# A change to a kernel

A Trainium2 kernel in Tile for eight cores. Each change is traced through the code before it is run; then its result is given, and at the end why.

## The inputs

From the reference program:

~~~python
kernel_name = 'mk_adj_resnorm_d4_adj_r2_e7fe7d'
~~~

The reference program's inputs, by name, type and shape, before any split over the cores:

~~~text
x: bfloat16 [2048, 256]
adj: bfloat16 [2048, 2048]
L0_gnn_W_sa: bfloat16 [256, 256]
L0_gnn_a_sa: bfloat16 [1, 512]
L0_gnn_W_gcnb: bfloat16 [256, 256]
L0_gnn_b_gcnb: bfloat16 [256]
L0_gnn_Wa: bfloat16 [1, 512]
L0_gnn_ba: bfloat16 [1]
L0_gnn_Wb: bfloat16 [1, 512]
L0_gnn_bb: bfloat16 [1]
L1_gnn_W: bfloat16 [8, 256, 32]
L1_gnn_b: bfloat16 [8, 32]
L2_gnn_W: bfloat16 [256, 256]
L2_gnn_b: bfloat16 [256]
L3_gnn_W: bfloat16 [256, 256]
L3_gnn_b: bfloat16 [256]
~~~

## The kernel

This version passes the check below.

~~~python
from concourse import bass, mybir
from concourse.masks import make_identity
BF = mybir.dt.bfloat16
F32 = mybir.dt.float32
ALU = mybir.AluOpType
ACT = mybir.ActivationFunctionType
ENG = mybir.EngineType
C8 = ("core_a", "core_b", "hbm")
EPS = 1e-5
CC = 0.01 / 0.99
def input_shard_spec():
    return {"x": (C8, None), "adj": (C8, None)}
def kernel(tc, ins, outs):
    nc = tc.nc
    ins = {k: v[:] for k, v in ins.items()}
    out = outs[0]
    groups = [list(range(8))]
    with tc.sbuf_pool(name="sb", bufs=1) as sb, tc.psum_pool(name="ps", bufs=1) as ps:
        def S(shape, dt, name, **kw):
            return sb.tile(shape, dt, name=name, **kw)
        xg0 = [S([128, 8, 256], BF, f"xg0_{t}") for t in range(2)]
        srg = S([128, 8, 4], F32, "srg")
        xg = [[S([128, 8, 256], BF, f"xg_{l}_{t}") for t in range(2)] for l in range(4)]
        sg = [[S([128, 8, 1], F32, f"sg_{l}_{t}") for t in range(2)] for l in range(3)]
        shared = [a[:] for p in sg for a in p] + [a[:] for a in xg0] + [srg[:]] + [a[:] for p in xg for a in p]
        ones = S([128, 128], BF, "ones")
        nc.vector.memset(ones[:], 1.0)
        nc.scalar.preload_act_table_set("exp_and_others")
        epst = S([128, 1], F32, "epst")
        nc.vector.memset(epst[:], EPS)
        dge = S([128, 1], F32, "dge")
        nc.vector.memset(dge[:], 1e-8)
        mhalf = S([128, 1], F32, "mhalf")
        nc.vector.memset(mhalf[:], -0.5)
        x_own = S([128, 2, 256], BF, "x_own")
        nc.sync.dma_start(out=x_own[:], in_=ins["x"].rearrange("(t p) d -> p t d", p=128))
        wsa = S([128, 2, 256], BF, "wsa")
        nc.sync.dma_start(out=wsa[:], in_=ins["L0_gnn_W_sa"].rearrange("(h p) e -> p h e", p=128))
        a_row = S([1, 512], BF, "a_row")
        nc.scalar.dma_start(out=a_row[:], in_=ins["L0_gnn_a_sa"])
        wrow = S([8, 128], BF, "wrow")
        adjn = [S([128, 2, 512], BF, f"adjn{g}") for g in range(4)]
        adj_v = ins["adj"].rearrange("(t p) m -> p t m", p=128)
        def adj_ld(eng, g):
            eng.dma_start(out=adjn[g][:], in_=adj_v[:, :, g * 512 : (g + 1) * 512])
        adj_ld(nc.sync, 0)
        adj_ld(nc.sync, 1)
        adj_ld(nc.sync, 2)
        bab = S([128, 2], BF, "bab")
        babf = S([128, 2], F32, "babf")
        wg = S([128, 2, 258], BF, "wg")
        bg = S([1, 256], BF, "bg")
        w1 = S([128, 2, 256], BF, "w1")
        w2n = S([128, 2, 256], BF, "w2n")
        w3n = S([128, 2, 256], BF, "w3n")
        b1 = S([128, 256], BF, "b1")
        b2 = S([128, 256], BF, "b2")
        b3 = S([128, 256], BF, "b3")
        ident = S([128, 128], BF, "ident")
        make_identity(nc, ident[:])
        EN = {ENG.PE, ENG.DVE, ENG.Activation, ENG.Pool, ENG.SP}
        with tc.collective(replica_groups=groups, shared_outs=shared, sems=17) as cc, tc.manual_schedule(engines=EN):
            sems = list(cc.sems)
            def bcast(i, dst, src, pat):
                inc = cc.remote_dma_broadcast_einops(dst, src, remote_sem=sems[i], repeat=pat)
                cc.wait_inc(sems[i], inc, acquire=[dst])
            dmy = ps.tile([128, 512], F32, name="dmy", tag="dmy", bufs=1)
            def warm(n):
                for _ in range(n):
                    nc.tensor.matmul(dmy[:], lhsT=ones[:, 0:128], rhs=ones[:, 0:1].to_broadcast([128, 512]), start=True, stop=True, skip_group_check=True)
            def PT(shape, dt, name, tag, bufs):
                return ps.tile(shape, dt, name=name, tag=tag, bufs=bufs)
            aT = S([128, 16, 256], BF, "aT")
            tps = []
            def adj_t(g):
                tp = PT([128, 4, 256], BF, "tp", "tp", 2)
                tps.append(tp)
                for j in range(4):
                    for t in range(2):
                        nc.tensor.transpose(tp[:, j, t * 128 : (t + 1) * 128], adjn[g][:, t, j * 128 : (j + 1) * 128], ident[:])
            def adj_c(eng, g):
                (nc.scalar.copy if eng else nc.vector.tensor_copy)(aT[:, g * 4 : g * 4 + 4, :], tps[g][:])
            warm(5)
            a_ps = PT([128, 512], F32, "a_ps", "y", 2)
            nc.tensor.matmul(a_ps[:], lhsT=ones[0:1, 0:128], rhs=a_row[:], start=True, stop=True)
            xT_ps = PT([128, 2, 256], BF, "xT_ps", "acc", 2)
            for t in range(2):
                for h in range(2):
                    nc.tensor.transpose(xT_ps[:, h, t * 128 : (t + 1) * 128], x_own[:, t, h * 128 : (h + 1) * 128], ident[:])
            xT = S([128, 2, 256], BF, "xT")
            nc.scalar.copy(xT[:], xT_ps[:])
            bcast(1, xg0[0][:], x_own[:, 0, :], "R p d -> S p R d")
            vf = S([128, 2, 2], F32, "vf")
            junk = S([128, 256], F32, "junk")
            vc = S([128, 2, 1], BF, "vc")
            vl = S([128, 2, 128], BF, "vl")
            def vec(s):
                for h in range(2):
                    nc.vector.scalar_tensor_tensor(
                        out=junk[:], in0=wsa[:, h, :], scalar=1.0, in1=a_ps[:, (1 - s) * 256 : (2 - s) * 256],
                        op0=ALU.mult, op1=ALU.mult, accum_out=vf[:, h, s : s + 1],
                    )
            vec(0)
            nc.vector.tensor_copy(vc[:], vf[:, :, 0:1])
            warm(2)
            sr_ps = PT([128, 2], F32, "sr_ps", "y", 2)
            k = 0
            for t in range(2):
                for h in range(2):
                    nc.tensor.matmul(sr_ps[:, t : t + 1], lhsT=xT[:, h, t * 128 : (t + 1) * 128], rhs=vc[:, h, :], start=(k == 0), stop=(k == 3), skip_group_check=True)
                    k += 1
            sr = S([128, 2, 2], F32, "sr")
            nc.scalar.activation(sr[:, 1, :], sr_ps[:], ACT.Exp, scale=-0.01)
            adj_ld(nc.scalar, 3)
            nc.vector.tensor_scalar(sr[:, 0, :], sr_ps[:], -1.0, None, op0=ALU.mult)
            bcast(0, srg[:], sr[:].rearrange("p a t -> p (a t)"), "R p f -> S p R f")
            bcast(2, xg0[1][:], x_own[:, 1, :], "R p d -> S p R d")
            nc.gpsimd.memset(wrow[0:1, 0:1], 0.0)
            nc.sync.dma_start(out=wrow[0:4, :], in_=ins["L0_gnn_Wa"].rearrange("o (k p) -> (o k) p", p=128))
            nc.sync.dma_start(out=wrow[4:8, :], in_=ins["L0_gnn_Wb"].rearrange("o (k p) -> (o k) p", p=128))
            nc.sync.dma_start(out=wg[:, :, 0:256], in_=ins["L0_gnn_W_gcnb"].rearrange("(h p) e -> p h e", p=128))
            nc.sync.dma_start(out=bg[:], in_=ins["L0_gnn_b_gcnb"].unsqueeze(0))
            nc.sync.dma_start(out=bab[:, 0:1], in_=ins["L0_gnn_ba"].partition_broadcast(128))
            nc.sync.dma_start(out=bab[:, 1:2], in_=ins["L0_gnn_bb"].partition_broadcast(128))
            for h in range(2):
                nc.sync.dma_start(out=w1[:, h].rearrange("p (h e) -> p h e", h=8), in_=ins["L1_gnn_W"].rearrange("h (k p) e -> k p h e", p=128)[h])
            nc.sync.dma_start(out=b1[:], in_=ins["L1_gnn_b"].rearrange("h e -> (h e)").partition_broadcast(128))
            nc.sync.dma_start(out=w2n[:], in_=ins["L2_gnn_W"].rearrange("(h p) e -> p h e", p=128))
            nc.sync.dma_start(out=w3n[:], in_=ins["L3_gnn_W"].rearrange("(h p) e -> p h e", p=128))
            nc.sync.dma_start(out=b2[:], in_=ins["L2_gnn_b"].partition_broadcast(128))
            nc.sync.dma_start(out=b3[:], in_=ins["L3_gnn_b"].partition_broadcast(128))
            vec(1)
            for h in range(2):
                nc.vector.tensor_scalar(vl[:, h, :], ones[:, 0:128], vf[:, h, 1:2], None, op0=ALU.mult)
            adj_t(0)
            adj_t(1)
            adj_c(1, 0)
            adj_c(0, 1)
            sl_ps = PT([128, 256], F32, "sl_ps", "sl", 1)
            for h in range(2):
                nc.tensor.matmul(sl_ps[:], lhsT=vl[:, h, :], rhs=xT[:, h, :], start=(h == 0), stop=(h == 1))
            accA = [PT([128, 264], F32, f"accA{t}", "acc", 2) for t in range(2)]
            lhs0 = lambda kk: xg0[kk // 8][:, kk % 8, :]
            def mm(acc, lhs, rhsT, t, ks, first, last):
                for i, (kk, c) in enumerate(ks):
                    for h in range(2):
                        nc.tensor.matmul(
                            acc[:, h * 128 : (h + 1) * 128], lhsT=lhs(kk)[:, h * 128 : (h + 1) * 128], rhs=rhsT[:, c, t * 128 : (t + 1) * 128],
                            start=(first and i == 0 and h == 0), stop=(last and i == len(ks) - 1 and h == 1), skip_group_check=True,
                        )
            KS = [[(t2 * 8 + r, r * 2 + t2) for r in range(8)] for t2 in range(2)]
            warm(1)
            adj_t(2)
            adj_c(0, 2)
            for t in range(2):
                mm(accA[t], lhs0, aT, t, KS[0][:4], True, False)
            vx = S([128, 2, 3], BF, "vx")
            tab = S([128, 2, 2], F32, "tab")
            epn = S([128, 2], F32, "epn")
            eT = S([128, 16, 256], BF, "eT")
            qm = S([128, 16, 256], BF, "qm")
            ex = S([128, 16, 256], BF, "ex")
            def e_exp(g):
                for kk in range(g * 4, g * 4 + 4):
                    nc.scalar.activation(ex[:, kk, :], sl_ps[:], ACT.Exp, scale=-0.99, bias=srg[:, kk // 2, kk % 2 : kk % 2 + 1])
            def e_qm(g):
                for kk in range(g * 4, g * 4 + 4):
                    nc.vector.tensor_scalar(qm[:, kk, :], aT[:, kk, :], 0.0, srg[:, kk // 2, 2 + kk % 2 : 3 + kk % 2], op0=ALU.not_equal, op1=ALU.mult)
            def e_min(g):
                a, b = g * 4, g * 4 + 4
                nc.vector.tensor_tensor(eT[:, a:b, :], ex[:, a:b, :], qm[:, a:b, :], op=ALU.min)
            for g in range(4):
                e_exp(g)
            e_qm(0)
            e_qm(1)
            def evac(eng, acc, name):
                s = S([128, 256], BF, name, tag="accs", bufs=4)
                if eng == 0:
                    nc.vector.tensor_copy(s[:], acc[:, 0:256])
                else:
                    nc.scalar.copy(s[:], acc[:, 0:256])
                return s
            KN = [(t2 * 8 + r, r * 2 + t2) for r in range(8) for t2 in range(2)]
            for t in range(2):
                mm(accA[t], lhs0, aT, t, KS[0][4:6], False, False)
            adj_t(3)
            adj_c(0, 3)
            e_min(0)
            wr_ps = PT([128, 8], BF, "wr_ps", "y", 2)
            nc.tensor.transpose(wr_ps[:], wrow[:], ident[0:8, 0:8])
            wrs = S([128, 8], BF, "wrs")
            nc.vector.tensor_copy(wrs[:], wr_ps[:])
            wv = wrs[:].rearrange("p (w k) -> p k w", w=2)
            for h in range(2):
                nc.gpsimd.tensor_copy(vx[:, h, 0:2], wv[:, 2 + h])
                nc.gpsimd.tensor_copy(wg[:, h, 256:258], wv[:, h])
            nc.gpsimd.tensor_copy(vx[:, :, 2:3], vf[:, :, 1:2])
            nc.gpsimd.tensor_copy(babf[:], bab[:])
            e_qm(2)
            e_min(1)
            for t in range(2):
                mm(accA[t], lhs0, aT, t, KS[1][:6], False, False)
            for t in range(2):
                mm(accA[t], lhs0, aT, t, KS[0][6:] + KS[1][6:], False, True)
            sm_ps = PT([128, 2, 3], F32, "sm_ps", "y", 2)
            k = 0
            for t in range(2):
                for h in range(2):
                    nc.tensor.matmul(sm_ps[:, t, :], lhsT=xT[:, h, t * 128 : (t + 1) * 128], rhs=vx[:, h, :], start=(k == 0), stop=(k == 3), skip_group_check=True)
                    k += 1
            sA = [evac(t, accA[t], f"sA{t}") for t in range(2)]
            e_qm(3)
            e_min(2)
            nc.vector.tensor_tensor(tab[:], sm_ps[:, :, 0:2], babf[:].unsqueeze(1).to_broadcast([128, 2, 2]), op=ALU.add)
            e_min(3)
            nc.scalar.activation(epn[:], sm_ps[:, :, 2], ACT.Exp, scale=0.01)
            nc.gpsimd.tensor_scalar(epn[:], epn[:], EPS, None, op0=ALU.mult)
            tb = S([128, 2, 256], F32, "tb")
            att = S([128, 2, 2], F32, "att")
            cst = S([128, 2, 2], F32, "cst")
            yb = [None, None]
            def post_a(t):
                yb[t] = PT([128, 258], F32, f"yb{t}", "y", 2)
                for h in range(2):
                    nc.tensor.matmul(yb[t][:], lhsT=sA[t][:, h * 128 : (h + 1) * 128], rhs=wg[:, h, :], start=(h == 0), stop=False, skip_group_check=True)
                nc.tensor.matmul(yb[t][:, 0:256], lhsT=ones[0:1, 0:128], rhs=bg[:], start=False, stop=True, skip_group_check=True)
                nc.vector.tensor_tensor(cst[:, t, :], yb[t][:, 256:258], tab[:, t, :], op=ALU.add)
                nc.scalar.activation(att[:, t, :], cst[:, t, :], ACT.Tanh, scale=0.5)
                nc.vector.tensor_scalar(cst[:, t, :], att[:, t, :], 0.5, 0.5, op0=ALU.mult, op1=ALU.add)
                nc.scalar.activation(tb[:, t, :], yb[t][:, 0:256], ACT.Copy, scale=cst[:, t, 1:2])
            accE = [PT([128, 264], F32, f"accE{t}", "acc", 2) for t in range(2)]
            mm(accE[0], lhs0, eT, 0, KN[:8], True, False)
            post_a(0)
            post_a(1)
            mm(accE[0], lhs0, eT, 0, KN[8:], False, True)
            sE = [None, None]
            sE[0] = evac(1, accE[0], "sE0")
            dn_ps = PT([128, 2], F32, "dn_ps", "tp", 2)
            ca = S([128, 2], F32, "ca")
            def den(t):
                for kk, c in KN:
                    nc.tensor.matmul(dn_ps[:, t : t + 1], lhsT=eT[:, c, t * 128 : (t + 1) * 128], rhs=ones[:, 0:1], start=(t == 0 and c == 0), stop=(t == 1 and c == 15), skip_group_check=True)
                nc.vector.tensor_tensor(ca[:, t : t + 1], dn_ps[:, t : t + 1], epn[:, t : t + 1], op=ALU.add)
                nc.vector.reciprocal(ca[:, t : t + 1], ca[:, t : t + 1])
                nc.vector.tensor_tensor(ca[:, t : t + 1], ca[:, t : t + 1], cst[:, t, 0:1], op=ALU.mult)
            den(0)
            ya = [None, None]
            z = [S([128, 256], F32, f"z{t}") for t in range(2)]
            th = [S([128, 256], F32, f"th{t}") for t in range(2)]
            u0 = [S([128, 256], BF, f"u0_{t}") for t in range(2)]
            def send(l, t, u):
                bcast(3 + 2 * l + t, xg[l][t][:], u[:], "R p d -> S p R d")
            def send_s(l, t, sc):
                bcast(11 + 2 * l + t, sg[l][t][:], sc[:], "R p f -> S p R f")
            onesd = S([128, 128], BF, "onesd")
            nc.gpsimd.memset(onesd[:], -1.0 / 256)
            w1c = S([128, 2, 256], BF, "w1c")
            wTr = S([128, 2, 2, 256], BF, "wTr")
            wT = [S([128, 2, 256], BF, f"wT{i}") for i in range(2)]
            def w_t():
                wp = PT([128, 2, 2, 256], BF, "wp", "sl", 1)
                for i, wn in enumerate((w2n, w3n)):
                    for oh in range(2):
                        for ih in range(2):
                            nc.tensor.transpose(wp[:, i, ih, oh * 128 : (oh + 1) * 128], wn[:, oh, ih * 128 : (ih + 1) * 128], ident[:])
                return wp
            dst_wc = []
            def center(src, dst, tag, bufs):
                wc = PT([128, 2, 256], F32, "wc", tag, bufs)
                dst_wc.append((dst, wc))
                for h in range(2):
                    nc.tensor.matmul(wc[:, h, :], lhsT=ident[:], rhs=src(h), start=(h == 0), stop=False, skip_group_check=True)
                    for h2 in range(2):
                        nc.tensor.matmul(wc[:, h, :], lhsT=onesd[:], rhs=src(h2), start=False, stop=(h == 1 and h2 == 1), skip_group_check=True)
            lnd = S([128, 2], F32, "lnd")
            lpd = S([128, 2], F32, "lpd")
            sqd = S([128, 2], F32, "sqd")
            epd = S([128, 2], F32, "epd")
            deg = S([128, 2], F32, "deg")
            def post_e(t):
                ya[t] = PT([128, 256], F32, f"ya{t}", "y", 2)
                for h in range(2):
                    nc.tensor.matmul(ya[t][:], lhsT=sE[t][:, h * 128 : (h + 1) * 128], rhs=wsa[:, h, :], start=(h == 0), stop=(h == 1))
                nc.vector.scalar_tensor_tensor(out=z[t][:], in0=ya[t][:], scalar=ca[:, t : t + 1], in1=tb[:, t, :], op0=ALU.mult, op1=ALU.add)
                nc.scalar.activation(th[t][:], z[t][:], ACT.Tanh, scale=0.5)
            def ln0(t):
                nc.vector.scalar_tensor_tensor(out=u0[t][:], in0=th[t][:], scalar=0.5, in1=x_own[:, t, :], op0=ALU.mult, op1=ALU.add)
                send(0, t, u0[t])
            mv = [[S([128, 2], F32, f"mv{l}_{t}") for t in range(2)] for l in range(4)]
            rs = [[S([128, 1], F32, f"rs{l}_{t}") for t in range(2)] for l in range(4)]
            def stats(l, t, src):
                st = S([128, 6], F32, f"st{l}_{t}")
                nc.vector.bn_stats(st[:], src)
                nc.vector.bn_aggr(mv[l][t][:], st[:])
            def rstd0(t):
                vv = S([128, 1], F32, f"vv{t}")
                nc.vector.tensor_scalar(vv[:], mv[0][t][:, 1:2], EPS, None, op0=ALU.add)
                nc.gpsimd.tensor_tensor(rs[0][t][:], vv[:], mhalf[:], op=ALU.pow)
                send_s(0, t, rs[0][t])
            def degrees():
                dg_ps = PT([128, 2], F32, "dg_ps", "sl", 1)
                for t in range(2):
                    for kk in range(16):
                        nc.tensor.matmul(
                            dg_ps[:, t : t + 1], lhsT=aT[:, kk, t * 128 : (t + 1) * 128], rhs=ones[:, 0:1],
                            start=(t == 0 and kk == 0), stop=(t == 1 and kk == 15), skip_group_check=True,
                        )
                nc.vector.tensor_copy(deg[:], dg_ps[:])
                nc.vector.tensor_scalar(epd[:], deg[:], 1e-8, EPS, op0=ALU.add, op1=ALU.mult)
            def deg_log():
                nc.scalar.activation(lpd[:], deg[:], ACT.Ln, bias=dge[:])
                nc.vector.tensor_scalar(lpd[:], lpd[:], 0.5, None, op0=ALU.mult)
                nc.vector.tensor_scalar(lnd[:], lpd[:], -1.0, None, op0=ALU.mult)
                nc.scalar.activation(sqd[:], lpd[:], ACT.Exp)
            wp = w_t()
            post_e(0)
            for i in range(2):
                nc.scalar.copy(wTr[:, i], wp[:, i])
            mm(accE[1], lhs0, eT, 1, KN, True, True)
            ln0(0)
            sE[1] = evac(1, accE[1], "sE1")
            stats(0, 0, u0[0][:])
            rstd0(0)
            den(1)
            post_e(1)
            ln0(1)
            nc.scalar.preload_act_table_set("natural_log_exp_and_others")
            stats(0, 1, u0[1][:])
            rstd0(1)
            center(lambda h: w1[:, h, :], w1c, "tp", 2)
            center(lambda h: wTr[:, 0, h, :], wT[0], "sl", 1)
            dg_ps = PT([128, 2], F32, "dg_ps", "tp", 2)
            for t in range(2):
                for kk in range(16):
                    nc.tensor.matmul(
                        dg_ps[:, t : t + 1], lhsT=aT[:, kk, t * 128 : (t + 1) * 128], rhs=ones[:, 0:1],
                        start=(t == 0 and kk == 0), stop=(t == 1 and kk == 15), skip_group_check=True,
                    )
            def deg_log():
                nc.vector.tensor_copy(deg[:], dg_ps[:])
                nc.vector.tensor_scalar(epd[:], deg[:], 1e-8, EPS, op0=ALU.add, op1=ALU.mult)
                nc.scalar.activation(lpd[:], deg[:], ACT.Ln, bias=dge[:])
                nc.vector.tensor_scalar(lpd[:], lpd[:], 0.5, None, op0=ALU.mult)
                nc.vector.tensor_scalar(lnd[:], lpd[:], -1.0, None, op0=ALU.mult)
                nc.scalar.activation(sqd[:], lpd[:], ACT.Exp)
            aS = [S([128, 8, 256], BF, f"aS{t}") for t in range(2)]
            bb = [[b1, b1], [S([128, 256], F32, f"bb2_{t}") for t in range(2)], [S([128, 256], F32, f"bb3_{t}") for t in range(2)]]
            def scale_a(l, t):
                for r in range(8):
                    if r % 4 == 3:
                        nc.scalar.activation(aS[t][:, r, :], aT[:, 2 * r + t, :], ACT.Copy, scale=sg[l - 1][t][:, r, :])
                    else:
                        nc.vector.tensor_scalar(aS[t][:, r, :], aT[:, 2 * r + t, :], sg[l - 1][t][:, r, :], None, op0=ALU.mult)
            def resid(l, t, u, sc):
                tmp = S([128, 256], F32, f"tmp{l}_{t}")
                rr = S([128, 256], BF, f"r{l}_{t}")
                nc.vector.tensor_scalar(tmp[:], u[:], mv[l - 1][t][:, 0:1], sc[:], op0=ALU.subtract, op1=ALU.mult)
                nc.gpsimd.tensor_tensor(rr[:], tmp[:], bb[l - 1][t][:], op=ALU.add)
                return rr
            uu, rsl = u0, rs[0]
            for l in range(1, 4):
                cur = xg[l - 1]
                y = [PT([128, 256], F32, f"yy{l}_{t}", "y", 2) for t in range(2)]
                acc = [PT([128, 264], F32, f"acc{l}_{t}", "acc", 2) for t in range(2)]
                def mml(n, t, ra, rb, first, last):
                    for r in range(ra, rb):
                        for h in range(2):
                            nc.tensor.matmul(
                                acc[n][:, h * 128 : (h + 1) * 128], lhsT=cur[t][:, r, h * 128 : (h + 1) * 128], rhs=aS[t][:, r, n * 128 : (n + 1) * 128],
                                start=(first and r == ra and h == 0), stop=(last and r == rb - 1 and h == 1), skip_group_check=True,
                            )
                rr = [None, None]
                if l > 1:
                    rr[0] = resid(l, 0, uu[0], rsl[0])
                scale_a(l, 0)
                if l == 1:
                    rr[0] = resid(l, 0, uu[0], rsl[0])
                    for dst, wc in dst_wc:
                        nc.scalar.copy(dst[:], wc[:])
                rr[1] = resid(l, 1, uu[1], rsl[1])
                scale_a(l, 1)
                if l == 1:
                    deg_log()
                    for t in range(2):
                        nc.gpsimd.tensor_scalar(bb[1][t][:], b2[:], deg[:, t : t + 1], None, op0=ALU.mult)
                        nc.gpsimd.tensor_scalar(bb[2][t][:], b3[:], sqd[:, t : t + 1], None, op0=ALU.mult)
                if l == 2:
                    nc.scalar.copy(dst_wc[2][0][:], dst_wc[2][1][:])
                mml(0, 0, 0, 8, True, False)
                mml(1, 0, 0, 4, True, False)
                mml(0, 1, 0, 8, False, True)
                s0 = evac(1, acc[0], f"s{l}_0")
                mml(1, 0, 4, 8, False, False)
                def wmm(t, s):
                    nc.tensor.matmul(y[t][:], lhsT=ident[:], rhs=rr[t][:], start=True, stop=False, skip_group_check=True)
                    for h in range(2):
                        rhs = w1c[:, h, :] if l == 1 else wT[l - 2][:, h, :]
                        nc.tensor.matmul(y[t][:], lhsT=s[:, h * 128 : (h + 1) * 128], rhs=rhs, start=False, stop=(h == 1), skip_group_check=True)
                wmm(0, s0)
                mml(1, 1, 0, 8, False, True)
                lv = [S([128, 1], F32, f"lv{l}_{t}") for t in range(2)]
                un = [S([128, 256], BF, f"u{l}_{t}") for t in range(2)]
                rq = [S([128, 1], F32, f"rq{t}") for t in range(2)] if l == 2 else rs[l]
                def ev(t):
                    nc.scalar.copy(un[t][:], y[t][:])
                    send(l, t, un[t])
                def rstd(t):
                    nc.scalar.activation(lv[t][:], mv[l][t][:, 1:2], ACT.Ln, bias=epst[:] if l < 3 else epd[:, t : t + 1])
                    nc.scalar.activation(rs[l][t][:], lv[t][:], ACT.Exp, scale=-0.5, bias=lnd[:, t : t + 1] if l == 2 else 0.0)
                    if l < 3:
                        send_s(l, t, rs[l][t])
                    if l == 2:
                        nc.scalar.activation(rq[t][:], lv[t][:], ACT.Exp, scale=-0.5, bias=lpd[:, t : t + 1])
                def fin(t):
                    nc.vector.tensor_scalar(un[t][:], y[t][:], mv[l][t][:, 0:1], rs[l][t][:], op0=ALU.subtract, op1=ALU.mult)
                    send(l, t, un[t])
                if l < 3:
                    ev(0)
                    stats(l, 0, un[0][:])
                    s1 = evac(0, acc[1], f"s{l}_1")
                    wmm(1, s1)
                    rstd(0)
                    ev(1)
                    stats(l, 1, un[1][:])
                    rstd(1)
                    if l == 1:
                        center(lambda h: wTr[:, 1, h, :], wT[1], "tp", 2)
                    warm(5 if l == 2 else 2)
                else:
                    stats(l, 0, y[0][:])
                    rstd(0)
                    s1 = evac(1, acc[1], f"s{l}_1")
                    wmm(1, s1)
                    fin(0)
                    stats(l, 1, y[1][:])
                    rstd(1)
                    fin(1)
                uu, rsl = un, rq
        ov = out.rearrange("(r t p) d -> t p r d", t=2, p=128)
        for t in range(2):
            nc.gpsimd.dma_start(out=ov[t], in_=xg[3][t][:])
~~~

## The check

Each version is built for the chip and then run in the instruction-level simulator with its race detector on. The run must end, and the outputs must be finite and agree with the reference within bounds. A version can fail by a data race, a semaphore race, a deadlock, NaN or inf, wrong values, a read of memory that it has not written, or a refusal by the build. The simulator fills memory that was never written with NaN and refuses most reads of bytes that still belong to an earlier tile. Tile gives a tile its slot at its first write; tiles of one tag take their slots in the order in which the code first writes them, while other ready work may be reordered; a deadlock over slots is found when the kernel is built.

## Change 1, to the kernel above

~~~diff
--- before.py
+++ after.py
@@ -80,7 +80,7 @@
                         nc.tensor.transpose(tp[:, j, t * 128 : (t + 1) * 128], adjn[g][:, t, j * 128 : (j + 1) * 128], ident[:])
             def adj_c(eng, g):
                 (nc.scalar.copy if eng else nc.vector.tensor_copy)(aT[:, g * 4 : g * 4 + 4, :], tps[g][:])
-            warm(5)
+            warm(4)
             a_ps = PT([128, 512], F32, "a_ps", "y", 2)
             nc.tensor.matmul(a_ps[:], lhsT=ones[0:1, 0:128], rhs=a_row[:], start=True, stop=True)
             xT_ps = PT([128, 2, 256], BF, "xT_ps", "acc", 2)
@@ -111,8 +111,8 @@
                     k += 1
             sr = S([128, 2, 2], F32, "sr")
             nc.scalar.activation(sr[:, 1, :], sr_ps[:], ACT.Exp, scale=-0.01)
+            nc.scalar.activation(sr[:, 0, :], sr_ps[:], ACT.Copy, scale=-1.0)
             adj_ld(nc.scalar, 3)
-            nc.vector.tensor_scalar(sr[:, 0, :], sr_ps[:], -1.0, None, op0=ALU.mult)
             bcast(0, srg[:], sr[:].rearrange("p a t -> p (a t)"), "R p f -> S p R f")
             bcast(2, xg0[1][:], x_own[:, 1, :], "R p d -> S p R d")
             nc.gpsimd.memset(wrow[0:1, 0:1], 0.0)
@@ -149,11 +149,18 @@
                             start=(first and i == 0 and h == 0), stop=(last and i == len(ks) - 1 and h == 1), skip_group_check=True,
                         )
             KS = [[(t2 * 8 + r, r * 2 + t2) for r in range(8)] for t2 in range(2)]
-            warm(1)
+            for t in range(2):
+                mm(accA[t], lhs0, aT, t, KS[0][:4], True, False)
             adj_t(2)
-            adj_c(0, 2)
-            for t in range(2):
-                mm(accA[t], lhs0, aT, t, KS[0][:4], True, False)
+            for t in range(2):
+                mm(accA[t], lhs0, aT, t, KS[1][:4], False, False)
+            adj_t(3)
+            wr_ps = PT([128, 8], BF, "wr_ps", "y", 2)
+            nc.tensor.transpose(wr_ps[:], wrow[:], ident[0:8, 0:8])
+            for t in range(2):
+                mm(accA[t], lhs0, aT, t, KS[0][4:6] + KS[1][4:6], False, False)
+            for t in range(2):
+                mm(accA[t], lhs0, aT, t, KS[0][6:] + KS[1][6:], False, True)
             vx = S([128, 2, 3], BF, "vx")
             tab = S([128, 2, 2], F32, "tab")
             epn = S([128, 2], F32, "epn")
@@ -173,6 +180,11 @@
                 e_exp(g)
             e_qm(0)
             e_qm(1)
+            adj_c(0, 2)
+            e_qm(2)
+            adj_c(0, 3)
+            e_min(1)
+            e_min(0)
             def evac(eng, acc, name):
                 s = S([128, 256], BF, name, tag="accs", bufs=4)
                 if eng == 0:
@@ -181,13 +193,6 @@
                     nc.scalar.copy(s[:], acc[:, 0:256])
                 return s
             KN = [(t2 * 8 + r, r * 2 + t2) for r in range(8) for t2 in range(2)]
-            for t in range(2):
-                mm(accA[t], lhs0, aT, t, KS[0][4:6], False, False)
-            adj_t(3)
-            adj_c(0, 3)
-            e_min(0)
-            wr_ps = PT([128, 8], BF, "wr_ps", "y", 2)
-            nc.tensor.transpose(wr_ps[:], wrow[:], ident[0:8, 0:8])
             wrs = S([128, 8], BF, "wrs")
             nc.vector.tensor_copy(wrs[:], wr_ps[:])
             wv = wrs[:].rearrange("p (w k) -> p k w", w=2)
@@ -196,12 +201,6 @@
                 nc.gpsimd.tensor_copy(wg[:, h, 256:258], wv[:, h])
             nc.gpsimd.tensor_copy(vx[:, :, 2:3], vf[:, :, 1:2])
             nc.gpsimd.tensor_copy(babf[:], bab[:])
-            e_qm(2)
-            e_min(1)
-            for t in range(2):
-                mm(accA[t], lhs0, aT, t, KS[1][:6], False, False)
-            for t in range(2):
-                mm(accA[t], lhs0, aT, t, KS[0][6:] + KS[1][6:], False, True)
             sm_ps = PT([128, 2, 3], F32, "sm_ps", "y", 2)
             k = 0
             for t in range(2):
@@ -288,12 +287,25 @@
                 send(0, t, u0[t])
             mv = [[S([128, 2], F32, f"mv{l}_{t}") for t in range(2)] for l in range(4)]
             rs = [[S([128, 1], F32, f"rs{l}_{t}") for t in range(2)] for l in range(4)]
+            aS = [S([128, 8, 256], BF, f"aS{t}") for t in range(2)]
+            def sc1(l, t, r):
+                if r % 4 == 3:
+                    nc.scalar.activation(aS[t][:, r, :], aT[:, 2 * r + t, :], ACT.Copy, scale=sg[l - 1][t][:, r, :])
+                else:
+                    nc.vector.tensor_scalar(aS[t][:, r, :], aT[:, 2 * r + t, :], sg[l - 1][t][:, r, :], None, op0=ALU.mult)
+            def scale_a(l, t, ra, rb):
+                for r in range(ra, rb):
+                    sc1(l, t, r)
             def stats(l, t, src):
                 st = S([128, 6], F32, f"st{l}_{t}")
                 nc.vector.bn_stats(st[:], src)
+                if l == 0 and t == 1:
+                    sc1(1, 0, 0)
                 nc.vector.bn_aggr(mv[l][t][:], st[:])
             def rstd0(t):
                 vv = S([128, 1], F32, f"vv{t}")
+                if t == 1:
+                    sc1(1, 0, 1)
                 nc.vector.tensor_scalar(vv[:], mv[0][t][:, 1:2], EPS, None, op0=ALU.add)
                 nc.gpsimd.tensor_tensor(rs[0][t][:], vv[:], mhalf[:], op=ALU.pow)
                 send_s(0, t, rs[0][t])
@@ -316,12 +328,13 @@
             post_e(0)
             for i in range(2):
                 nc.scalar.copy(wTr[:, i], wp[:, i])
-            mm(accE[1], lhs0, eT, 1, KN, True, True)
+            mm(accE[1], lhs0, eT, 1, KN[:8], True, False)
+            den(1)
+            mm(accE[1], lhs0, eT, 1, KN[8:], False, True)
             ln0(0)
             sE[1] = evac(1, accE[1], "sE1")
             stats(0, 0, u0[0][:])
             rstd0(0)
-            den(1)
             post_e(1)
             ln0(1)
             nc.scalar.preload_act_table_set("natural_log_exp_and_others")
@@ -343,14 +356,7 @@
                 nc.vector.tensor_scalar(lpd[:], lpd[:], 0.5, None, op0=ALU.mult)
                 nc.vector.tensor_scalar(lnd[:], lpd[:], -1.0, None, op0=ALU.mult)
                 nc.scalar.activation(sqd[:], lpd[:], ACT.Exp)
-            aS = [S([128, 8, 256], BF, f"aS{t}") for t in range(2)]
             bb = [[b1, b1], [S([128, 256], F32, f"bb2_{t}") for t in range(2)], [S([128, 256], F32, f"bb3_{t}") for t in range(2)]]
-            def scale_a(l, t):
-                for r in range(8):
-                    if r % 4 == 3:
-                        nc.scalar.activation(aS[t][:, r, :], aT[:, 2 * r + t, :], ACT.Copy, scale=sg[l - 1][t][:, r, :])
-                    else:
-                        nc.vector.tensor_scalar(aS[t][:, r, :], aT[:, 2 * r + t, :], sg[l - 1][t][:, r, :], None, op0=ALU.mult)
             def resid(l, t, u, sc):
                 tmp = S([128, 256], F32, f"tmp{l}_{t}")
                 rr = S([128, 256], BF, f"r{l}_{t}")
@@ -371,14 +377,15 @@
                             )
                 rr = [None, None]
                 if l > 1:
+                    scale_a(l, 0, 0, 2)
                     rr[0] = resid(l, 0, uu[0], rsl[0])
-                scale_a(l, 0)
+                scale_a(l, 0, 2, 8)
                 if l == 1:
                     rr[0] = resid(l, 0, uu[0], rsl[0])
                     for dst, wc in dst_wc:
                         nc.scalar.copy(dst[:], wc[:])
                 rr[1] = resid(l, 1, uu[1], rsl[1])
-                scale_a(l, 1)
+                scale_a(l, 1, 0, 8)
                 if l == 1:
                     deg_log()
                     for t in range(2):
~~~

### Trace

1. The diff, hunk by hunk.
- `warm(5)` becomes `warm(4)`: one fewer matmul into `dmy`, tag "dmy".
- `sr[:, 0, :]` is now written by `nc.scalar.activation(..., ACT.Copy, scale=-1.0)` from `sr_ps` instead of by VectorE, before `adj_ld(nc.scalar, 3)`.
- The PE block after `KS`: `warm(1)` and the early `adj_c(0, 2)` leave. The new order is mm `KS[0][:4]`, `adj_t(2)`, mm `KS[1][:4]`, `adj_t(3)`, the `wr_ps` transpose, mm `KS[0][4:6] + KS[1][4:6]`, mm `KS[0][6:] + KS[1][6:]`. It touches `aT`, `accA`, tags "tp", "acc" and "y".
- After `e_qm(1)`: `adj_c(0, 2)`, `e_qm(2)`, `adj_c(0, 3)`, `e_min(1)`, `e_min(0)` are inserted.
- Two later blocks lose the copies, transposes and matmuls that moved up.
- `aS`, `sc1` and a four-argument `scale_a` move up; `stats(0,1)` and `rstd0(1)` call `sc1(1,0,0)` and `sc1(1,0,1)`.
- `den(1)` moves between the halves of `accE[1]`.
- The old `aS` and `scale_a` are removed, and the layer loop's calls take ranges.

2. `warm(4)`: each matmul into `dmy` has `start=True, stop=True`, and nothing reads `dmy`. The count carries no data.

3. `sr`: is the ScalarE write legal and complete? `sr_ps` is `[128, 2]` F32 in PSUM, which ScalarE may read, and `sr[:, 0, :]` is `[128, 2]` F32 in SBUF. Column pair 1 is the `Exp` line just above. Both precede `bcast(0, srg[:], sr[:]...)`, so the four floats sent have writers. The value is still minus `sr_ps`.

4. Slots of "tp", two buffers. `adj_t(0)` and `adj_t(1)` fill them; `adj_c(1, 0)` on ScalarE and `adj_c(0, 1)` on VectorE are written before `sl_ps`. `adj_t(2)` needs the release of `tps[0]` or `tps[1]`, and `adj_t(3)` that of the other. Both releasing copies come earlier, and neither depends on the moved matmuls, so no slot cycle forms here.

5. Slots of "y": `a_ps`, `sr_ps`, `wr_ps`, `sm_ps`. `wr_ps` takes the slot of `a_ps`, whose last reader is `vec(1)`, printed before `adj_t(0)`, or that of `sr_ps`, read by the two activations. `sm_ps` takes the other. The transpose of `wrow` follows its memset and both of its DMAs in the code.

6. Now the bytes of `aT` that the moved matmuls read. `KS[t2]` holds `(t2*8 + r, r*2 + t2)`, and the second number is the `aT` row `c`. `adj_c(eng, g)` writes `aT[:, g*4 : g*4+4, :]`.
- First call, `KS[0][:4]`: c = 0, 2, 4, 6. These lie in groups 0 and 1, written by `adj_c(1, 0)` and `adj_c(0, 1)`.
- Next, `KS[1][:4]`: c = 1, 3, 5, 7. Same groups, written.
- Middle, `KS[0][4:6] + KS[1][4:6]`: c = 8, 10, 9, 11. Group 2.
- Last, `KS[0][6:] + KS[1][6:]`: c = 12, 14, 13, 15. Group 3.

7. Who writes group 2 before the middle call? Before the change, `adj_c(0, 2)` stood directly after `adj_t(2)`, ahead of every matmul on c = 8 to 11. In the changed code that line is gone, and the one copy of group 2 is `adj_c(0, 2)` after `e_qm(1)`, which comes after both matmul calls in the code. Group 3 is alike: `adj_c(0, 3)` formerly preceded the final call and now follows it.

8. Could the tracker make the matmul wait for the later copy anyway? Tile records read-after-write, write-after-read and write-after-write from the access history as each instruction is traced. At the middle call that history holds writes of `aT` rows 0 to 7 only. For rows 8 to 11 there is no producer, so there is no wait on one. When `adj_c(0, 2)` is traced, its write finds earlier readers, so the edge runs the other way: the copy waits for the matmuls. The wrong order is therefore enforced, not left to chance, so it is not an unordered race.

9. Is there an older value in those rows? `aT = S([128, 16, 256], BF, "aT")` is one allocation in pool `sb` with `bufs=1` under its own name. No memset or DMA targets it; `adj_c` is its only writer. `adj_t(2)` and `adj_t(3)` write `tps[2]` and `tps[3]` in PSUM, not `aT`. Rows 8 to 15 are never written when PE reads them as the moving operand, and the simulator holds NaN there.

10. Does this become a deadlock first? The matmuls need `xg0`, rows of `aT` and `accA`; none waits on the late copies. VectorE reaches `adj_c(0, 2)` after `e_qm(0)` and `e_qm(1)`, and its wait is on matmuls that can run. No cycle appears. The NaN would travel through `accA`, `sA`, `yb` and so to `tb`, but the unwritten read comes before it.

11. `sc1(1, 0, 0)` and `sc1(1, 0, 1)` read `sg[0][0]`. `send_s(0, 0, ...)` is inside `rstd0(0)`, which precedes `stats(0, 1, ...)`; its `wait_inc` has `acquire=[dst]`. Rows 0 and 1 plus `scale_a(l, 0, 2, 8)` cover all eight at l = 1; later layers call `scale_a(l, 0, 0, 2)` first. This closes.

12. `den(1)` earlier: does column 1 of `dn_ps` accumulate properly? `den(0)` issues `start` once at c = 0, clearing the bank's bits. The Trainium skill's PSUM page says a matmul without the flag overwrites where the bit is clear, so column 1's first matmul overwrites and later ones add. `cst` and `epn` have earlier writers. The next "tp" user, the first `center`, still comes after.

13. Weighing: one fault stands, and it holds on every schedule. The group 2 matmuls read `aT` rows 8 to 11 before `adj_c(0, 2)` exists in the trace, and group 3 repeats it. The forecast is a read of memory never written; NaN in the outputs would be its consequence.

Verdict before the run: it reads memory that it has not written, or goes out of bounds (chance of passing: 4 in 100).

### Result

The version read memory that it had not written, or went out of bounds.

~~~text
concourse.bass_interp.WorkerFailure: Worker process crashed during simulation: 1 (exit code 1), 2 (exit code 1)
Worker 1 raised RuntimeError: Attempt to read data for sbuf tensor aT_161 (id: 46) accessed memory that's uninitialized
(The other workers' errors are in this exception's `raised`, and on stderr.)
~~~

## Trying a fix

Steps 7 to 9 already found this fault: the uninitialized `aT_161` in worker 1's error is `aT`, whose rows 8 to 15 PE reads first. A repair must trace both late matmul loops after `adj_c(0, 3)`; moving the loops, not the copies, keeps the change's order on each engine.

~~~diff
--- before.py
+++ after.py
@@ -158,8 +158,4 @@
             wr_ps = PT([128, 8], BF, "wr_ps", "y", 2)
             nc.tensor.transpose(wr_ps[:], wrow[:], ident[0:8, 0:8])
-            for t in range(2):
-                mm(accA[t], lhs0, aT, t, KS[0][4:6] + KS[1][4:6], False, False)
-            for t in range(2):
-                mm(accA[t], lhs0, aT, t, KS[0][6:] + KS[1][6:], False, True)
             vx = S([128, 2, 3], BF, "vx")
             tab = S([128, 2, 2], F32, "tab")
@@ -184,4 +180,8 @@
             e_qm(2)
             adj_c(0, 3)
+            for t in range(2):
+                mm(accA[t], lhs0, aT, t, KS[0][4:6] + KS[1][4:6], False, False)
+            for t in range(2):
+                mm(accA[t], lhs0, aT, t, KS[0][6:] + KS[1][6:], False, True)
             e_min(1)
             e_min(0)
~~~

Both copies now precede the loops, so each matmul on rows 8 to 15 waits for its writer. No PE instruction lies between the old and new places, so PE order stays. The new waits run from PE to VectorE, whose copies need only `adj_t(2)` and `adj_t(3)`, issued earlier, so no cycle forms. The remaining risk is a fault hidden in the untested later hunks, chiefly early `sc1` or moved `den(1)`; both look ordered. Chance of passing: 88 in 100.

The patched version passed the check.

The run confirms that the order of copies and loops was the fault; it did not test the later hunks one by one, and the patched version was not run on a chip. The patch cures the fault and gives up nothing in either engine's order. "need only `adj_t(2)` and `adj_t(3)`" is false: on VectorE both copies also follow `e_qm(0)` and `e_qm(1)`, and `adj_c(0, 3)` follows `e_qm(2)` too; all three need `srg`. "A repair must trace both late matmul loops after `adj_c(0, 3)`" is too strict: the middle loop reads only group 2 and could also stand directly after `adj_c(0, 2)`.

## Why change 1 failed

The deciding rule is that Tile derives dependencies from the accesses traced so far, so a read with no earlier write waits for no producer. Before the change, the copies of groups 2 and 3 were each printed directly after their transposes and ahead of their matmuls.

A chip would be harmed too (not run): TensorE would multiply whatever bytes SBUF held there, and the wrong sums would flow through `sA` into the result.

The trace in hindsight. The forecast before the first run was right. Steps 6 and 7 decided it, by listing the `c` values of each call and finding the single copy that writes each group of four rows; step 8 showed that no edge could rescue the order, and step 9 that no earlier writer exists.

The message bears out step 10, that the unwritten read comes before any NaN in an output. The pass of the patched version, which keeps the `sc1` calls, the earlier `den(1)` and the ScalarE write of `sr`, agrees with steps 3, 11 and 12 in the simulator.

To carry over. When a change moves matmuls earlier and the copies that fill their operand later, list the operand rows each call reads and check that the copy writing each row is traced before it. Under Tile, a reader placed first waits for no later writer.
